# A change to a kernel

A Trainium2 kernel in Tile for eight cores. Each change is traced through the code before it is run; then its result is given, and at the end why.

## The inputs

From the reference program:

~~~python
kernel_name = 'mk_prb_d1_jaxref_r8_00089e'
~~~

The reference program's inputs, by name, type and shape, before any split over the cores:

~~~text
L0_attn_hidden_states: bfloat16 [4, 1024, 256]
L0_attn_W_in: bfloat16 [256, 4640]
L0_attn_b_in: bfloat16 [4640]
L0_attn_conv_w: bfloat16 [2560, 4]
L0_attn_conv_b: bfloat16 [2560]
L0_attn_A_log: bfloat16 [32]
L0_attn_D_param: bfloat16 [32]
L0_attn_dt_bias: bfloat16 [32]
L0_attn_norm_w: bfloat16 [2048]
L0_attn_W_out: bfloat16 [2048, 256]
L0_attn_b_out: bfloat16 [256]
L0_attn_mup_vector: bfloat16 [4640]
L0_ffn_W_router: bfloat16 [8, 256]
L0_ffn_W_sgate: bfloat16 [1, 256]
L0_ffn_Ws_gate_up: bfloat16 [256, 1408]
L0_ffn_Ws_down: bfloat16 [704, 256]
L0_ffn_We_gate_up: bfloat16 [8, 256, 352]
L0_ffn_We_down: bfloat16 [8, 176, 256]
~~~

## The kernel

This version passes the check below. Parts that the changes do not touch are left out, as marked.

~~~python
import ml_dtypes
import numpy as np
from concourse import bass, mybir
from concourse.libnrt import (
    PhysicalAddress,
    get_dma_mask_from_physical,
    logical_to_physical_core_id,
)
ACT = mybir.ActivationFunctionType
OP = mybir.AluOpType
BF = mybir.dt.bfloat16
F32 = mybir.dt.float32
AX = mybir.AxisListType
NT = 4
T = 512
NJ = 20
NH = 32
NF = 17
BIG = 30000.0
LN88 = 4.4773368
K_SEG = 117
def input_shard_spec():
    return {"L0_attn_hidden_states": (("core_a", "core_b"), "hbm", None)}
def _consts():
    p = np.arange(128)
    ident = np.eye(128, dtype=np.float32)
    same = (p[:, None] // 64) == (p[None, :] // 64)
    upto = (same & (p[:, None] <= p[None, :])).astype(np.float32)
    after = (same & (p[:, None] > p[None, :])).astype(np.float32)
# ... lines 30 to 32 left out
    for gi in range(8):
# ... lines 34 to 36 left out
    ones = np.ones((128, 128), np.float32)
    id32 = (p[:, None] % 32 == np.arange(32)[None, :]).astype(np.float32)
    eye64 = (p[:, None] % 64 == np.arange(64)[None, :]).astype(np.float32)
# ... lines 40 to 42 left out
    for sp in range(3):
# ... lines 44 to 47 left out
    col = np.arange(1024)
    for sp in range(3):
# ... lines 50 to 53 left out
    return small.astype(ml_dtypes.bfloat16), r.astype(ml_dtypes.bfloat16)
def _peer(arm, rank):
    base = arm.logical - arm.logical % 8
    pa = PhysicalAddress.from_phys(
        logical_to_physical_core_id(base + rank, arm.node_id_4), node_id=arm.node_id_4
    )
    return pa, get_dma_mask_from_physical(arm.pa.phys, pa.phys)
def kernel(tc, ins, outs):
    nc = tc.nc
    ins = {k: t[tuple(slice(None) for _ in t.shape)] for k, t in ins.items()}
# ... lines 64 to 69 left out
    pools = []
    def open_pool(**kw):
        cm = kw.pop("kind")(**kw)
        pool = cm.__enter__()
        pools.append(cm)
        return pool
    sb = open_pool(kind=tc.sbuf_pool, name="sb", bufs=1)
    wk = open_pool(kind=tc.sbuf_pool, name="wk", bufs=2)
    cbp_pool = open_pool(kind=tc.sbuf_pool, name="cbpool", bufs=3)
    dr = open_pool(kind=tc.tile_pool, name="dr", bufs=1, space=bass.MemoryType.DRAM)
    mmp = open_pool(kind=tc.psum_pool, name="mmp", bufs=4)
    big = open_pool(kind=tc.psum_pool, name="big", bufs=1)
    def S(shape, dt, name, tag=None):
        return sb.tile(shape, dt, name=name, tag=tag or name)
    def PB(name, dt=F32, shape=(128, 512)):
        return mmp.tile(list(shape), dt, name=name, tag="mm")
    def BIGP(name):
        return big.tile([128, 4, 512], F32, name=name, tag="big")
    v, a, g, pe = nc.vector, nc.scalar, nc.gpsimd, nc.tensor
    x_sb = S([128, NT, 256], BF, "x_sb")
    nc.sync.dma_start(out=x_sb[:], in_=x_in[0].rearrange("(i p) d -> p i d", p=128))
    cst = S([128, small_np.shape[1]], BF, "cst")
    nc.scalar.dma_start(out=cst[:, 0:864], in_=small_dram[:, 0:864])
    ident = cst[:, 0:128]
    upto = cst[:, 128:256]
    after = cst[:, 256:384]
    ind = [cst[:, 384:512], cst[:, 512:640]]
    ones = cst[:, 640:768]
    id32 = cst[:, 768:800]
    eye64 = cst[:, 800:864]
# ... lines 100 to 102 left out
    winx = S([128, 2, 2592], BF, "winx", "D")
# ... lines 104 to 123 left out
    for n in range(4):
        nc.sync.dma_start(out=hv[:, n, :], in_=hsrc[n].partition_broadcast(128))
    for q in range(4):
        nc.sync.dma_start(
            out=winx[:, :, q * 512 : q * 512 + 512], in_=wv[:, :, 2048 + q * 512 : 2560 + q * 512]
        )
    cb = S([128, NJ, 32], BF, "cb")
    cbv = ins["L0_attn_conv_b"].rearrange("(j r q) -> r j q", r=4, q=32)
    for r in range(4):
        nc.sync.dma_start(out=cb[32 * r : 32 * r + 1, :, :], in_=cbv[r : r + 1, :, :])
    nc.sync.dma_start(out=cst[:, 864:2080], in_=small_dram[:, 864:2080])
    nc.sync.dma_start(out=hv[:, 4, :], in_=hsrc[4].partition_broadcast(128))
    bo = S([128, 256], BF, "bo")
    nc.sync.dma_start(out=bo[:], in_=ins["L0_attn_b_out"].partition_broadcast(128))
    wgu = S([128, 2, 2, 2112], BF, "wgu", "B")
    wg, wu = wgu[:, 0], wgu[:, 1]
    we = ins["L0_ffn_We_gate_up"]
    wsv = ins["L0_ffn_Ws_gate_up"]
    for k in range(2):
        ks = slice(k * 128, (k + 1) * 128)
        for dst, c0, s0 in ((wg, 0, 0), (wu, 176, 704)):
# ... lines 145 to 163 left out
    mv = S([128, NT, 2], F32, "mv")
    eps = S([128, 1], F32, "eps")
    g.memset(eps[:], 1e-5)
    rstd = S([128, NT], F32, "rstd")
    xn_b = wk.tile([128, 2, NT, 256], BF, name="xn_b", tag="gt")
    xn_hi, xn_lo = xn_b[:, 0], xn_b[:, 1]
    xnT = S([128, 2, T], BF, "xnT")
    xnTl = wk.tile([128, 2, T], BF, name="xnTl", tag="rb")
    xnTh = S([128, 2, 4], BF, "xnTh")
    g.memset(xnTh[:], 0.0)
    par = S([128, 1], F32, "par")
    for i in range(NT):
        st = wk.tile([128, 6], F32, name="bst", tag="bst")
        v.bn_stats(st[:], x_sb[:, i, :])
        v.bn_aggr(mv[:, i, :], st[:])
    a.activation(rstd[:], mv[:, :, 1], ACT.Sqrt, bias=eps[:, 0:1])
    v.reciprocal(rstd[:], rstd[:])
    for i in range(NT):
        v.tensor_scalar(xn_hi[:, i, :], x_sb[:, i, :], mv[:, i, 0:1], rstd[:, i : i + 1], OP.subtract, OP.mult)
    xf = wk.tile([128, NT, 256], F32, name="xf", tag="sq")
    for i in range(NT):
        g.tensor_scalar(xf[:, i, :], x_sb[:, i, :], mv[:, i, 0:1], rstd[:, i : i + 1], OP.subtract, OP.mult)
    g.tensor_tensor(xn_lo, xf[:], xn_hi, OP.subtract)
    order_eng = {mybir.EngineType.PE, mybir.EngineType.Activation}
    man = tc.manual_schedule(engines=order_eng)
    man.__enter__()
    warm = PB("warm")
    for _ in range(12):
        pe.matmul(warm[:], ident, cst[:, 0:512], start=True, stop=True)
    vecs = S([128, 88], F32, "vecs")
    tv = PB("tv", BF, (128, 88))
    pe.transpose(tv[:], vr[:], ident[0:88, 0:88])
    v.tensor_copy(vecs[:], tv[:])
    mup = vecs[:, 36:72]
    bx = vecs[:, 16:36]
    tw = PB("tw", BF, (128, 4, NJ))
    cwk = cw[:].rearrange("j (p k) -> j k p", k=4)
    for k in range(4):
        pe.transpose(tw[:, k, :], cwk[:, k, :], ident[0:NJ, 0:NJ])
    wconv = S([128, NJ, 4], F32, "wconv")
    v.tensor_tensor(
        wconv[:].rearrange("p j k -> p k j"), tw[:], mup[:, 16:36].unsqueeze(1).broadcast_to([128, 4, NJ]), OP.mult
    )
    diag = S([128, NJ * 4, 32], BF, "diag", "C")
    wcf = wconv[:].rearrange("p j k -> p (j k)")
    for eng, c0, c1 in ((v, 64, 80), (g, 0, 32), (g, 32, 64)):
        eng.tensor_tensor(
            diag[:, c0:c1, :],
            id32.unsqueeze(1).broadcast_to([128, c1 - c0, 32]),
            wcf[:, c0:c1].unsqueeze(2).broadcast_to([128, c1 - c0, 32]),
            OP.mult,
        )
    tp = PB("tp_hi", BF, (128, 2, T))
    for i in range(NT):
        for k in range(2):
            pe.transpose(tp[:, k, i * 128 : (i + 1) * 128], xn_hi[:, i, k * 128 : (k + 1) * 128], ident)
    v.tensor_copy(xnT[:, 0, :], tp[:, 0, :])
    a.copy(xnT[:, 1, :], tp[:, 1, :])
    xnl = S([128, 2, 4], BF, "xnl")
    v.tensor_copy(xnl[:], xnT[:, :, T - 4 : T])
    groups = [list(range(8))]
    with tc.collective(replica_groups=groups, shared_outs=[xnTh[:]], sems=1, stream="halo") as cc:
        for arm in tc.SwitchCoreId([mybir.EngineType.Pool], n=128):
# ... lines 227 to 229 left out
            if rank % 2 == 0:
                cc.remote_dma(
                    xnTh[:],
                    xnl[:],
                    remote_sem=cc.sems[0],
                    pid=pa.pnc,
                    routing_id=pa.rid,
                    dma_engine_mask=mask,
                )
            else:
                cc.wait_entry_barrier(synchronizes=[xnTh[:]])
                cc.wait_inc(cc.sems[0], bin(mask).count("1"), acquire=[xnTh[:]])
    twr = PB("twr", BF, (128, 2, 10))
    for k in range(2):
        pe.transpose(twr[:, k, 0:9], wr[:, k * 128 : (k + 1) * 128], ident[0:9, 0:9])
    wrT = S([128, 2, 10], BF, "wrT")
    v.tensor_copy(wrT[:, :, 0:9], twr[:, :, 0:9])
    bz = S([128, 16], F32, "bz")
    v.tensor_mul(bz[:], vecs[:, 0:16], mup[:, 0:16])
    xp = S([128, NJ, 516], BF, "xp", "A")
    x_tok = S([128, NT, NJ, 128], BF, "x_tok")
    def in_proj(j, on_act):
        ps = PB("inx")
        for k in range(2):
            pe.matmul(ps[:], winx[:, k, j * 128 : (j + 1) * 128], xnT[:, k, :], start=(k == 0), stop=(k == 1))
        if on_act:
            a.activation(xp[:, j, 4:516], ps[:], ACT.Identity, bias=bx[:, j : j + 1])
        else:
            v.tensor_scalar(xp[:, j, 4:516], ps[:], bx[:, j : j + 1], None, OP.add)
# ... lines 259 to 290 left out
    def split3(src, dsts, nm, shape):
        rem = src
        for n, d in enumerate(dsts):
            v.tensor_copy(d, rem)
            if n < 2:
                nr = wk.tile([128, 128], F32, name="rem" + nm, tag="rem")
                nrv = nr[:].rearrange("p (i h) -> p i h", i=shape)
                v.tensor_sub(nrv, rem, d)
                rem = nrv
    las = S([128, 3, NT, 32], BF, "las")
    split3(la[:], [las[:, n] for n in range(3)], "a", NT)
    for j in range(4, 16):
        in_proj(j, j % 2)
    halo = PB("halo", F32, (128, NJ, 4))
    for j in range(NJ):
        for k in range(2):
            pe.matmul(
                halo[:, j, 0:3],
                winx[:, k, j * 128 : (j + 1) * 128],
                xnTh[:, k, 1:4],
                start=(k == 0),
                stop=(k == 1),
            )
    hal = S([128, NJ, 3], F32, "hal")
    v.tensor_tensor(hal[:], halo[:, :, 0:3], bx.unsqueeze(2).broadcast_to([128, NJ, 3]), OP.add)
    v.tensor_scalar(xp[:, :, 1:4], hal[:], par[:, 0:1], None, OP.mult)
    sums = PB("sums", F32, (128, 4, 128))
    for m, mat in enumerate((upto, after, ind[0], ind[1])):
        for n in range(3):
# ... lines 320 to 326 left out
    esum = S([128, 4, NT, 32], F32, "esum")
# ... lines 328 to 360 left out
    msk = S([128, NT, 8], F32, "msk")
    v.tensor_tensor(msk[:], lg[:, :, 0:8], mx[:, :, 1:2].broadcast_to([128, NT, 8]), OP.is_ge)
    v.tensor_mul(msk[:], msk[:], ex[:, :, 0:8])
    v.tensor_tensor(cwt[:, :, 0:8], msk[:], sm[:, :, 0:1].broadcast_to([128, NT, 8]), OP.mult)
    v.tensor_copy(cwt[:, :, 8:9], sm[:, :, 1:2])
    wdec = S([128, NT, 32], BF, "wdec")
    v.tensor_tensor(wdec[:], esum[:, 1], dt[:], OP.mult)
    dec = S([128, 8, 8], F32, "dec")
    for r in range(4):
        v.tensor_copy(
            dec[32 * r : 32 * r + 32].rearrange("p (i c) g -> p c i g", c=2),
            esum[32 * r : 32 * r + 32, 2:4].rearrange("p c i (g r) -> p c i g r", r=4)[:, :, :, :, r],
        )
    pfin = S([128, 8, 8], F32, "pfin")
    g.memset(pfin[:, 7, :], 1.0)
    for n in range(6, -1, -1):
        g.tensor_tensor(pfin[:, n, :], pfin[:, n + 1, :], dec[:, n + 1, :], OP.mult)
    diagp = wk.tile([128, 8, 8, 32], BF, name="diagp", tag="sq")
    g.tensor_tensor(
        diagp[:].rearrange("p n g q -> p (n g) q"),
        id32.unsqueeze(1).broadcast_to([128, 64, 32]),
        pfin[:].rearrange("p n g -> p (n g)").unsqueeze(2).broadcast_to([128, 64, 32]),
        OP.mult,
    )
    cvb = BIGP("cvb")
    def conv_group(i, js, c0):
        w = len(js) * 32
        for r in range(4):
            pe.matmul(
                cvb[:, r, c0 : c0 + w],
                ones[32 * r : 32 * r + 1, :],
                cb[32 * r : 32 * r + 1, js[0] : js[0] + len(js), :],
                start=True,
                stop=False,
                skip_group_check=True,
            )
        for n, j in enumerate(js):
            for k in range(4):
                for r in range(4):
                    rs = slice(32 * r, 32 * r + 32)
                    pe.matmul(
                        cvb[:, r, c0 + n * 32 : c0 + n * 32 + 32],
                        xp[rs, j, 1 + k + i * 128 : 129 + k + i * 128],
                        diag[rs, j * 4 + k, :],
                        start=False,
                        stop=(k == 3),
                        skip_group_check=True,
                    )
        a.activation(
            x_tok[:, i, js[0] : js[0] + len(js), :].rearrange("p j (r q) -> p j r q", r=4),
            cvb[:, :, c0 : c0 + w].rearrange("p r (j q) -> p j r q", q=32),
            ACT.Silu,
        )
    for i in range(NT):
        conv_group(i, [16, 17, 18, 19], i * 128)
    cum = S([128, NT, 32], F32, "cum")
    v.tensor_copy(cum[:].rearrange("p i h -> p (i h)"), sums[:, 0, :])
    vt = S([128, NT, 32], F32, "vt")
    v.tensor_sub(vt[:], lnd[:], cum[:])
    vpad = wk.tile([128, NT, 2, 128], BF, name="vpad", tag="rb")
    v.tensor_copy(
        vpad[:].rearrange("p i f c -> p (i f) c"), vconst.unsqueeze(1).broadcast_to([128, 2 * NT, 128])
    )
    vpv = vpad[:].rearrange("p i f c -> p (i f) c")
# ... lines 425 to 434 left out
    scr2 = dr.tile([9, T], BF, name="scr2")
    nc.sync.dma_start(out=scr2[:], in_=cwT[:].rearrange("e i t -> e (i t)"))
    def gate_rows(j):
        t = cbp_pool.tile([128, T], BF, name="cbc", tag="cbc")
        q = j * 128
        end = min(q + 128, 2112)
        while q < end:
            e = min(q // 176, 8)
            nxt = end if e == 8 else min(end, (e + 1) * 176)
            nc.sync.dma_start(
                out=t[q - j * 128 : nxt - j * 128, :], in_=scr2[e, :].partition_broadcast(nxt - q)
            )
            q = nxt
        return t
# ... lines 449 to 458 left out
    scr = dr.tile([3, 32, NT, 2, 64], BF, name="scr")
    nc.sync.dma_start(out=scr[:].rearrange("n h i c t -> (n h) i (c t)"), in_=cumT[:])
    def seg_rows(i):
        for n in range(3):
            nc.sync.dma_start(
                out=rrs[i % 2][111 + 2 * n : 113 + 2 * n].rearrange("c f (h t) -> c (f h) t", t=64),
                in_=scr[n, :, i].rearrange("h c t -> c h t"),
            )
# ... lines 467 to 470 left out
    def ffn_up(j):
        m = min(128, 2112 - j * 128)
        ga = PB("ga")
        ua = PB("ua")
        for dst, w in ((ga, wg), (ua, wu)):
            for k in range(2):
                pe.matmul(dst[0:m, :], w[:, k, j * 128 : j * 128 + m], xnT[:, k, :], start=(k == 0), stop=(k == 1))
        cbc = gate[j] = gate_rows(j) if j <= 11 else gate[11]
        sg = wk.tile([128, 512], BF, name="sg", tag="sg")
        a.activation(sg[0:m, :], ga[0:m, :], ACT.Silu)
        v.tensor_mul(sg[0:m, :], sg[0:m, :], cbc[0:m, :])
        v.tensor_mul(hid[0:m, j, :], ua[0:m, :], sg[0:m, :])
    bc_ch = wk.tile([128, 4, T], BF, name="bc_ch", tag="gt")
    ce = S([128, NT, 8, 128], BF, "ce", "D")
    sloc = S([128, 2 * NT, 512], BF, "sloc")
    def chunk_states(i):
        bw = wk.tile([128, 8, 4, 32], BF, name="bw", tag="bw")
        v.tensor_tensor(
            bw[:],
            x_tok[:, i, 16:18, :].rearrange("p j (g s) -> p (j g) s", g=4).unsqueeze(2).broadcast_to([128, 8, 4, 32]),
            wdec[:, i].rearrange("p (g r) -> p g r", r=4).unsqueeze(3).broadcast_to([128, 8, 4, 32]),
            OP.mult,
        )
        sp = [PB("sp0"), PB("sp1")]
        for gi in range(8):
            for r in range(4):
                h = gi * 4 + r
                for c in range(2):
                    pe.matmul(
                        sp[c][32 * r : 32 * r + 32, gi * 64 : gi * 64 + 64],
                        bw[64 * c : 64 * c + 64, gi, r, :],
                        x_tok[64 * c : 64 * c + 64, i, h // 2, (h % 2) * 64 : (h % 2) * 64 + 64],
                        start=True,
                        stop=True,
                    )
        v.tensor_copy(sloc[:, 2 * i, :], sp[0][:])
        a.copy(sloc[:, 2 * i + 1, :], sp[1][:])
    def c_rows(i):
        bp = PB("bp", BF, (128, 4, 128))
        for n in range(4):
            pe.transpose(bp[:, n, :], x_tok[:, i, 16 + n, :], ident)
        v.tensor_copy(bc_ch[:, :, i * 128 : (i + 1) * 128], bp[:])
        ct = wk.tile([128, 8, 4, 32], BF, name="ct", tag="rb")
        g.tensor_tensor(
            ct[:],
            x_tok[:, i, 18:20, :].rearrange("p j (g s) -> p (j g) s", g=4).unsqueeze(2).broadcast_to([128, 8, 4, 32]),
            esum[:, 0, i].rearrange("p (g r) -> p g r", r=4).unsqueeze(3).broadcast_to([128, 8, 4, 32]),
            OP.mult,
        )
        return ct
    def c_scaled(i, ct):
        cp = PB("cp", BF, (128, 8, 128))
        for gi in range(8):
            pe.transpose(cp[:, gi, :], ct[:, gi].rearrange("p r s -> p (r s)"), ident)
        v.tensor_copy(ce[:, i], cp[:])
    cts = {}
    for i in range(NT):
        conv_group(i, list(range(0, 8)), 0)
        if i:
            chunk_states(i - 1)
        conv_group(i, list(range(8, 16)), 256)
        cts[i] = c_rows(i)
        if i:
            c_scaled(i - 1, cts[i - 1])
    ffn_up(0)
    chunk_states(3)
    c_scaled(3, cts[3])
    ffn_up(1)
    sfp = PB("sfp")
    for n in range(8):
        for gi in range(8):
            for r in range(4):
                rs = slice(32 * r, 32 * r + 32)
                pe.matmul(
                    sfp[rs, gi * 64 : gi * 64 + 64],
                    diagp[rs, n, gi, :],
                    sloc[rs, n, gi * 64 : gi * 64 + 64],
                    start=(n == 0 and gi == 0),
                    stop=(n == 7),
                    skip_group_check=True,
                )
    sfin = S([128, 512], BF, "sfin")
    a.copy(sfin[:], sfp[:])
    st0 = S([128, 512], BF, "st0")
    g.memset(st0[:], 0.0)
    sts = [st0] + [S([128, 512], BF, "st%d" % n) for n in range(1, 8)]
    with tc.collective(replica_groups=groups, shared_outs=[st0[:]], sems=1) as cc:
        for arm in tc.SwitchCoreId([mybir.EngineType.Pool], n=128):
            rank = arm.logical % 8
            pa, mask = _peer(arm, rank ^ 1)
            if rank % 2 == 0:
                cc.remote_dma(
                    st0[:], sfin[:], remote_sem=cc.sems[0], pid=pa.pnc, routing_id=pa.rid, dma_engine_mask=mask
                )
            else:
                cc.wait_entry_barrier(synchronizes=[st0[:]])
                cc.wait_inc(cc.sems[0], bin(mask).count("1"), acquire=[st0[:]])
    for n in range(7):
        tmp = wk.tile([128, 512], F32, name="rtmp", tag="rtmp")
        g.tensor_tensor(
            tmp[:].rearrange("p (g q) -> p g q", q=64),
            sts[n][:].rearrange("p (g q) -> p g q", q=64),
            dec[:, n, :].unsqueeze(2).broadcast_to([128, 8, 64]),
            OP.mult,
        )
        g.tensor_tensor(sts[n + 1][:], tmp[:], sloc[:, n, :], OP.add)
    sz = S([128, 16, T], BF, "sz", "A")
    def gate_z(j):
        zp = PB("zp")
        for k in range(2):
            pe.matmul(zp[:], winz[:, k, j * 128 : (j + 1) * 128], xnT[:, k, :], start=(k == 0), stop=(k == 1))
        a.activation(sz[:, j, :], zp[:], ACT.Silu, bias=bz[:, j : j + 1], scale=mup[:, j : j + 1])
    for j in range(16):
        if j + 2 < NF:
            ffn_up(j + 2)
        gate_z(j)
    wo = S([128, 16, 256], BF, "wo", "Z")
    nc.sync.dma_start(out=wo[:], in_=ins["L0_attn_W_out"].rearrange("(j p) d -> p j d", p=128))
    for j in range(16):
        v.tensor_scalar(wo[:, j, :], wo[:, j, :], vecs[:, 72 + j : 73 + j], None, OP.mult)
    dskip = S([128, NH, 64], BF, "dskip", "C")
    g.tensor_tensor(
        dskip[:],
        eye64.unsqueeze(1).broadcast_to([128, NH, 64]),
        hv[:, 4, :].unsqueeze(2).broadcast_to([128, NH, 64]),
        OP.mult,
    )
    cbp = BIGP("cbp")
    for i in range(NT):
        for c in range(2):
            t0 = i * 128 + c * 64
            for gh in range(2):
                for r in range(4):
                    rs = slice(32 * r, 32 * r + 32)
                    col = (i * 2 + gh) * 64
                    pe.matmul(
                        cbp[64 * c : 64 * c + 64, r, col : col + 64],
                        bc_ch[rs, gh, t0 : t0 + 64],
                        bc_ch[rs, 2 + gh, t0 : t0 + 64],
                        start=True,
                        stop=True,
                    )
    cbm = S([128, NT, 2, 4, 64], BF, "cbm")
    for i in range(NT):
        v.tensor_copy(
            cbm[:, i],
            cbp[:, :, i * 128 : (i + 1) * 128].rearrange("p r (f t) -> p f r t", f=2),
        )
    pools.pop().__exit__(None, None, None)
    half = open_pool(kind=tc.psum_pool, name="half", bufs=2)
    acc = S([128, NT, 256], F32, "acc")
    g.tensor_tensor(acc[:], x_sb[:], bo[:].unsqueeze(1).broadcast_to([128, NT, 256]), OP.add)
    mall = S([128, NT, NH, 64], BF, "mall", "B")
    mts = [mall[:, i] for i in range(NT)]
    def within(i):
        for qd in range(4):
            sgp = PB("sgp")
            pe.matmul(
                sgp[:],
                lt[0:K_SEG, i * 2 + qd // 2, :],
                rrs[i % 2][0:K_SEG, qd // 2, (qd % 2) * 512 : (qd % 2) * 512 + 512],
                start=True,
                stop=True,
            )
            ee = wk.tile([128, 512], BF, name="ee", tag="ee")
            a.activation(ee[:], sgp[:], ACT.Exp)
            v.tensor_tensor(
                mts[i][:, qd * 8 : qd * 8 + 8, :].rearrange("p (g r) t -> p g r t", r=4),
                ee[:].rearrange("p (g r t) -> p g r t", g=2, r=4),
                cbm[:, i, qd // 2, (qd % 2) * 2 : (qd % 2) * 2 + 2, :].unsqueeze(2).broadcast_to([128, 2, 4, 64]),
                OP.mult,
            )
        v.tensor_add(mts[i], mts[i], dskip[:])
        if i + 2 < NT:
            seg_rows(i + 2)
    def ffn_down(i):
        fp = PB("fp", F32, (128, 256))
        for j in range(NF):
            m = min(128, 2112 - j * 128)
            pe.matmul(
                fp[:], hid[0:m, j, i * 128 : (i + 1) * 128], wd[0:m, j, :], start=(j == 0), stop=(j == NF - 1)
            )
        v.tensor_tensor(acc[:, i, :], fp[:], acc[:, i, :], OP.add)
    gat = dr.tile([8, NT, 128, 256], BF, name="gat")
    zero = S([128, 256], BF, "zero")
    g.memset(zero[:], 0.0)
    nc.sync.dma_start(
        out=gat[:].rearrange("r i p d -> p (r i) d"), in_=zero[:].unsqueeze(1).broadcast_to([128, 32, 256])
    )
    osb = S([128, NT, 256], BF, "osb")
    def scan_half(i, f, gt, sq):
        mt = mts[i]
        yp = half.tile([128, 2, 512], F32, name="yp", tag="yp")
        for gi in range(8):
            for hh in range(2):
                h = gi * 4 + 2 * f + hh
                for c in range(2):
                    cs_ = slice(64 * c, 64 * c + 64)
                    pe.matmul(
                        yp[64 * hh : 64 * hh + 64, c, gi * 64 : gi * 64 + 64],
                        x_tok[cs_, i, h // 2, hh * 64 : hh * 64 + 64],
                        mt[cs_, h, :],
                        start=(gi == 0),
                        stop=False,
                        skip_group_check=True,
                    )
        for c in range(2):
            for gi in range(8):
                for hh in range(2):
                    r = 2 * f + hh
                    rs = slice(32 * r, 32 * r + 32)
                    pe.matmul(
                        yp[64 * hh : 64 * hh + 64, c, gi * 64 : gi * 64 + 64],
                        sts[2 * i + c][rs, gi * 64 : gi * 64 + 64],
                        ce[rs, i, gi, c * 64 : c * 64 + 64],
                        start=False,
                        stop=True,
                        skip_group_check=True,
                    )
        gv = gt[:].rearrange("p (g f) (c t) -> p f c g t", f=2, c=2)[:, f]
        zv = sz[:, :, i * 128 : (i + 1) * 128].rearrange("p (g f) (c t) -> p f c g t", f=2, c=2)[:, f]
        v.tensor_tensor(gv, yp[:].rearrange("p c (g t) -> p c g t", t=64), zv, OP.mult)
        fv = lambda t: t[:].rearrange("p (g f) t -> p f g t", f=2)[:, f]
        a.activation(fv(sq), fv(gt), ACT.Square)
    def scan_tiles():
        gt = wk.tile([128, 16, 128], BF, name="gt", tag="gt")
        sq = wk.tile([128, 16, 128], BF, name="sq", tag="sq")
        return gt, sq
    def scan_out(i):
        y = scan_tiles()
        scan_half(i, 0, *y)
        scan_half(i, 1, *y)
        return y
    def norm_out(i, gt, sq):
        vp = PB("vp", F32, (8, 128))
        for j in range(16):
            pe.matmul(vp[:], mean[:, j // 2, :], sq[:, j, :], start=(j == 0), stop=(j == 15))
        s8 = wk.tile([8, 128], F32, name="s8", tag="s8")
        a.activation(s8[:], vp[:], ACT.Sqrt, bias=eps[0:8, 0:1])
        rs8 = wk.tile([8, 128], BF, name="rs8", tag="rs8")
        with nc.allow_low_precision("the factor multiplies bf16 operands"):
            v.reciprocal(rs8[:], s8[:])
        rb = wk.tile([128, 8, 128], BF, name="rb", tag="rb")
        for q in range(2):
            rbp = PB("rbp", F32, (128, 4, 128))
            for n in range(4):
                pe.matmul(rbp[:, n, :], rows[:, 4 * q + n, :], rs8[:], start=True, stop=True)
            a.copy(rb[:, 4 * q : 4 * q + 4, :], rbp[:])
        yn = wk.tile([128, 16, 128], BF, name="yn", tag="sq")
        v.tensor_tensor(
            yn[:].rearrange("p (g f) t -> p g f t", f=2),
            gt[:].rearrange("p (g f) t -> p g f t", f=2),
            rb[:].unsqueeze(2).broadcast_to([128, 8, 2, 128]),
            OP.mult,
        )
        return yn
    ov = out.rearrange("b s d -> (b s) d").rearrange("(r i p) d -> i p r d", r=8, p=128)
    def project(cc, i, yn):
        op = PB("op", F32, (128, 256))
        for j in range(16):
            pe.matmul(op[:], yn[:, j, :], wo[:, j, :], start=(j == 0), stop=(j == 15))
        v.tensor_tensor(osb[:, i, :], op[:], acc[:, i, :], OP.add)
        for arm in tc.SwitchCoreId([mybir.EngineType.Pool], n=128):
            rank = arm.logical % 8
            if rank != 0:
                pa, mask = _peer(arm, 0)
                cc.remote_dma(
                    gat[rank, i],
                    osb[:, i, :],
                    remote_sem=cc.sems[i],
                    pid=pa.pnc,
                    routing_id=pa.rid,
                    dma_engine_mask=mask,
                )
            else:
                total = 0
                for src in range(1, 8):
                    base = arm.logical - rank
                    spa = logical_to_physical_core_id(base + src, arm.node_id_4)
                    total += bin(get_dma_mask_from_physical(spa, arm.pa.phys)).count("1")
                if i == 0:
                    cc.wait_entry_barrier(synchronizes=[gat[:]])
                cc.wait_inc(cc.sems[i], total, acquire=[gat[:, i]])
        nc.sync.dma_start(out=ov[i][:, 1:8, :], in_=gat[1:8, i].rearrange("r p d -> p r d"))
        nc.sync.dma_start(out=ov[i][:, 0, :], in_=osb[:, i, :])
    with tc.collective(replica_groups=groups, shared_outs=[gat[:]], sems=NT, stream="gather") as cc:
        y = {}
        within(0)
        within(1)
        ffn_down(0)
        y[0] = scan_out(0)
        within(2)
        ffn_down(1)
        within(3)
        y[1] = scan_out(1)
        yn = norm_out(0, *y[0])
        ffn_down(2)
        y[2] = scan_out(2)
        project(cc, 0, yn)
        yn = norm_out(1, *y[1])
        ffn_down(3)
        y[3] = scan_out(3)
        project(cc, 1, yn)
        yn = norm_out(2, *y[2])
        project(cc, 2, yn)
        yn = norm_out(3, *y[3])
        project(cc, 3, yn)
    man.__exit__(None, None, None)
    for cm in reversed(pools):
        cm.__exit__(None, None, None)
~~~

## The check

Each version is built for the chip and then run in the instruction-level simulator with its race detector on. The run must end, and the outputs must be finite and agree with the reference within bounds. A version can fail by a data race, a semaphore race, a deadlock, NaN or inf, wrong values, a read of memory that it has not written, or a refusal by the build. The simulator fills memory that was never written with NaN and refuses most reads of bytes that still belong to an earlier tile. Tile gives a tile its slot at its first write; tiles of one tag take their slots in the order in which the code first writes them, while other ready work may be reordered; a deadlock over slots is found when the kernel is built. The race detector takes semaphore waits and drains, with what follows from them, as order. Queue order serves between TensorE's matmuls and transposes, except in the row-tile case below; on another engine it does not order a compute instruction's write after an earlier compute instruction's read, whatever the distance. It also counts as data races, when nothing orders them, two engines on one PSUM bank and 32-partition quadrant, reads included; two matmuls from different row tiles of one tiling mode into one bank and quadrant; and two Pool instructions in which different Q7 cores both read or both write the same 16 partitions, the cores being counted from each operand's start partition. A wait on an engine's compute instruction covers its earlier compute instructions. Most reads of SBUF or PSUM bytes last written under another tensor's name are refused, padding included.

## Change 1, to the kernel above

~~~diff
--- before.py
+++ after.py
@@ -78,13 +78,13 @@
     cbp_pool = open_pool(kind=tc.sbuf_pool, name="cbpool", bufs=3)
     dr = open_pool(kind=tc.tile_pool, name="dr", bufs=1, space=bass.MemoryType.DRAM)
     mmp = open_pool(kind=tc.psum_pool, name="mmp", bufs=4)
-    big = open_pool(kind=tc.psum_pool, name="big", bufs=1)
+    half = open_pool(kind=tc.psum_pool, name="half", bufs=2)
     def S(shape, dt, name, tag=None):
         return sb.tile(shape, dt, name=name, tag=tag or name)
     def PB(name, dt=F32, shape=(128, 512)):
         return mmp.tile(list(shape), dt, name=name, tag="mm")
-    def BIGP(name):
-        return big.tile([128, 4, 512], F32, name=name, tag="big")
+    def PAIR(name):
+        return half.tile([128, 2, 512], F32, name=name, tag="pair")
     v, a, g, pe = nc.vector, nc.scalar, nc.gpsimd, nc.tensor
     x_sb = S([128, NT, 256], BF, "x_sb")
     nc.sync.dma_start(out=x_sb[:], in_=x_in[0].rearrange("(i p) d -> p i d", p=128))
@@ -127,10 +127,10 @@
         nc.sync.dma_start(
             out=winx[:, :, q * 512 : q * 512 + 512], in_=wv[:, :, 2048 + q * 512 : 2560 + q * 512]
         )
-    cb = S([128, NJ, 32], BF, "cb")
-    cbv = ins["L0_attn_conv_b"].rearrange("(j r q) -> r j q", r=4, q=32)
-    for r in range(4):
-        nc.sync.dma_start(out=cb[32 * r : 32 * r + 1, :, :], in_=cbv[r : r + 1, :, :])
+    cb = S([128, NJ, 64], BF, "cb")
+    cbv = ins["L0_attn_conv_b"].rearrange("(j r q) -> r j q", r=2, q=64)
+    for r in range(2):
+        nc.sync.dma_start(out=cb[64 * r : 64 * r + 1, :, :], in_=cbv[r : r + 1, :, :])
     nc.sync.dma_start(out=cst[:, 864:2080], in_=small_dram[:, 864:2080])
     nc.sync.dma_start(out=hv[:, 4, :], in_=hsrc[4].partition_broadcast(128))
     bo = S([128, 256], BF, "bo")
@@ -180,11 +180,7 @@
     v.reciprocal(rstd[:], rstd[:])
     for i in range(NT):
         v.tensor_scalar(xn_hi[:, i, :], x_sb[:, i, :], mv[:, i, 0:1], rstd[:, i : i + 1], OP.subtract, OP.mult)
-    xf = wk.tile([128, NT, 256], F32, name="xf", tag="sq")
-    for i in range(NT):
-        g.tensor_scalar(xf[:, i, :], x_sb[:, i, :], mv[:, i, 0:1], rstd[:, i : i + 1], OP.subtract, OP.mult)
-    g.tensor_tensor(xn_lo, xf[:], xn_hi, OP.subtract)
-    order_eng = {mybir.EngineType.PE, mybir.EngineType.Activation}
+    order_eng = {mybir.EngineType.PE, mybir.EngineType.Activation, mybir.EngineType.Pool}
     man = tc.manual_schedule(engines=order_eng)
     man.__enter__()
     warm = PB("warm")
@@ -204,13 +200,13 @@
     v.tensor_tensor(
         wconv[:].rearrange("p j k -> p k j"), tw[:], mup[:, 16:36].unsqueeze(1).broadcast_to([128, 4, NJ]), OP.mult
     )
-    diag = S([128, NJ * 4, 32], BF, "diag", "C")
+    diag = S([128, NJ * 4, 64], BF, "diag", "C")
     wcf = wconv[:].rearrange("p j k -> p (j k)")
-    for eng, c0, c1 in ((v, 64, 80), (g, 0, 32), (g, 32, 64)):
+    def conv_taps(eng, c0, c1):
         eng.tensor_tensor(
             diag[:, c0:c1, :],
-            id32.unsqueeze(1).broadcast_to([128, c1 - c0, 32]),
-            wcf[:, c0:c1].unsqueeze(2).broadcast_to([128, c1 - c0, 32]),
+            eye64.unsqueeze(1).broadcast_to([128, c1 - c0, 64]),
+            wcf[:, c0:c1].unsqueeze(2).broadcast_to([128, c1 - c0, 64]),
             OP.mult,
         )
     tp = PB("tp_hi", BF, (128, 2, T))
@@ -239,6 +235,13 @@
             else:
                 cc.wait_entry_barrier(synchronizes=[xnTh[:]])
                 cc.wait_inc(cc.sems[0], bin(mask).count("1"), acquire=[xnTh[:]])
+    conv_taps(v, 64, 80)
+    conv_taps(g, 0, 32)
+    xf = wk.tile([128, NT, 256], F32, name="xf", tag="sq")
+    for i in range(NT):
+        g.tensor_scalar(xf[:, i, :], x_sb[:, i, :], mv[:, i, 0:1], rstd[:, i : i + 1], OP.subtract, OP.mult)
+    g.tensor_tensor(xn_lo, xf[:], xn_hi, OP.subtract)
+    conv_taps(g, 32, 64)
     twr = PB("twr", BF, (128, 2, 10))
     for k in range(2):
         pe.transpose(twr[:, k, 0:9], wr[:, k * 128 : (k + 1) * 128], ident[0:9, 0:9])
@@ -301,19 +304,6 @@
     split3(la[:], [las[:, n] for n in range(3)], "a", NT)
     for j in range(4, 16):
         in_proj(j, j % 2)
-    halo = PB("halo", F32, (128, NJ, 4))
-    for j in range(NJ):
-        for k in range(2):
-            pe.matmul(
-                halo[:, j, 0:3],
-                winx[:, k, j * 128 : (j + 1) * 128],
-                xnTh[:, k, 1:4],
-                start=(k == 0),
-                stop=(k == 1),
-            )
-    hal = S([128, NJ, 3], F32, "hal")
-    v.tensor_tensor(hal[:], halo[:, :, 0:3], bx.unsqueeze(2).broadcast_to([128, NJ, 3]), OP.add)
-    v.tensor_scalar(xp[:, :, 1:4], hal[:], par[:, 0:1], None, OP.mult)
     sums = PB("sums", F32, (128, 4, 128))
     for m, mat in enumerate((upto, after, ind[0], ind[1])):
         for n in range(3):
@@ -365,41 +355,48 @@
     v.tensor_copy(cwt[:, :, 8:9], sm[:, :, 1:2])
     wdec = S([128, NT, 32], BF, "wdec")
     v.tensor_tensor(wdec[:], esum[:, 1], dt[:], OP.mult)
+    halo = PB("halo", F32, (128, NJ, 4))
+    for j in range(NJ):
+        for k in range(2):
+            pe.matmul(
+                halo[:, j, 0:3],
+                winx[:, k, j * 128 : (j + 1) * 128],
+                xnTh[:, k, 1:4],
+                start=(k == 0),
+                stop=(k == 1),
+            )
+    hal = S([128, NJ, 3], F32, "hal")
+    v.tensor_tensor(hal[:], halo[:, :, 0:3], bx.unsqueeze(2).broadcast_to([128, NJ, 3]), OP.add)
+    v.tensor_scalar(xp[:, :, 1:4], hal[:], par[:, 0:1], None, OP.mult)
     dec = S([128, 8, 8], F32, "dec")
-    for r in range(4):
-        v.tensor_copy(
-            dec[32 * r : 32 * r + 32].rearrange("p (i c) g -> p c i g", c=2),
-            esum[32 * r : 32 * r + 32, 2:4].rearrange("p c i (g r) -> p c i g r", r=4)[:, :, :, :, r],
-        )
-    pfin = S([128, 8, 8], F32, "pfin")
-    g.memset(pfin[:, 7, :], 1.0)
-    for n in range(6, -1, -1):
-        g.tensor_tensor(pfin[:, n, :], pfin[:, n + 1, :], dec[:, n + 1, :], OP.mult)
-    diagp = wk.tile([128, 8, 8, 32], BF, name="diagp", tag="sq")
-    g.tensor_tensor(
-        diagp[:].rearrange("p n g q -> p (n g) q"),
-        id32.unsqueeze(1).broadcast_to([128, 64, 32]),
-        pfin[:].rearrange("p n g -> p (n g)").unsqueeze(2).broadcast_to([128, 64, 32]),
-        OP.mult,
-    )
-    cvb = BIGP("cvb")
-    def conv_group(i, js, c0):
-        w = len(js) * 32
-        for r in range(4):
+    for q in range(4):
+        for c in range(2):
+            v.tensor_copy(
+                dec[32 * q : 32 * q + 32].rearrange("p (i c) (f r) -> p c i f r", c=2, f=2)[:, c],
+                esum[32 * q : 32 * q + 32, 2 + c].rearrange("p i (f q r) -> p q i f r", f=2, q=4)[:, q],
+            )
+    dcum = S([128, 8, 8], F32, "dcum")
+    g.tensor_copy(dcum[:, 1, :], dec[:, 0, :])
+    for n in range(2, 8):
+        g.tensor_tensor(dcum[:, n, :], dcum[:, n - 1, :], dec[:, n - 1, :], OP.mult)
+    def conv_group(i, js):
+        cv = PAIR("cv")
+        w = len(js) * 64
+        for r in range(2):
             pe.matmul(
-                cvb[:, r, c0 : c0 + w],
-                ones[32 * r : 32 * r + 1, :],
-                cb[32 * r : 32 * r + 1, js[0] : js[0] + len(js), :],
+                cv[:, r, 0:w],
+                ones[64 * r : 64 * r + 1, :],
+                cb[64 * r : 64 * r + 1, js[0] : js[0] + len(js), :],
                 start=True,
                 stop=False,
                 skip_group_check=True,
             )
         for n, j in enumerate(js):
             for k in range(4):
-                for r in range(4):
-                    rs = slice(32 * r, 32 * r + 32)
+                for r in range(2):
+                    rs = slice(64 * r, 64 * r + 64)
                     pe.matmul(
-                        cvb[:, r, c0 + n * 32 : c0 + n * 32 + 32],
+                        cv[:, r, n * 64 : n * 64 + 64],
                         xp[rs, j, 1 + k + i * 128 : 129 + k + i * 128],
                         diag[rs, j * 4 + k, :],
                         start=False,
@@ -407,12 +404,12 @@
                         skip_group_check=True,
                     )
         a.activation(
-            x_tok[:, i, js[0] : js[0] + len(js), :].rearrange("p j (r q) -> p j r q", r=4),
-            cvb[:, :, c0 : c0 + w].rearrange("p r (j q) -> p j r q", q=32),
+            x_tok[:, i, js[0] : js[0] + len(js), :].rearrange("p j (r q) -> p j r q", r=2),
+            cv[:, :, 0:w].rearrange("p r (j q) -> p j r q", q=64),
             ACT.Silu,
         )
     for i in range(NT):
-        conv_group(i, [16, 17, 18, 19], i * 128)
+        conv_group(i, [16, 17, 18, 19])
     cum = S([128, NT, 32], F32, "cum")
     v.tensor_copy(cum[:].rearrange("p i h -> p (i h)"), sums[:, 0, :])
     vt = S([128, NT, 32], F32, "vt")
@@ -482,98 +479,103 @@
         v.tensor_mul(hid[0:m, j, :], ua[0:m, :], sg[0:m, :])
     bc_ch = wk.tile([128, 4, T], BF, name="bc_ch", tag="gt")
     ce = S([128, NT, 8, 128], BF, "ce", "D")
-    sloc = S([128, 2 * NT, 512], BF, "sloc")
-    def chunk_states(i):
-        bw = wk.tile([128, 8, 4, 32], BF, name="bw", tag="bw")
+    st = S([128, 9, 512], BF, "st")
+    def blocks(t):
+        return t.rearrange("p (b q) -> p b q", q=64)
+    def per_block(t):
+        return t.unsqueeze(2).broadcast_to([128, 8, 64])
+    def weighted(i):
+        xw = wk.tile([128, 32, 64], BF, name="xw", tag="sq")
         v.tensor_tensor(
-            bw[:],
-            x_tok[:, i, 16:18, :].rearrange("p j (g s) -> p (j g) s", g=4).unsqueeze(2).broadcast_to([128, 8, 4, 32]),
-            wdec[:, i].rearrange("p (g r) -> p g r", r=4).unsqueeze(3).broadcast_to([128, 8, 4, 32]),
+            xw[:],
+            x_tok[:, i, 0:16, :].rearrange("p j (h q) -> p (j h) q", h=2),
+            wdec[:, i].unsqueeze(2).broadcast_to([128, 32, 64]),
             OP.mult,
         )
+        return xw
+    def chunk_states(i, xw):
         sp = [PB("sp0"), PB("sp1")]
-        for gi in range(8):
-            for r in range(4):
-                h = gi * 4 + r
+        for f in range(2):
+            for q in range(4):
+                gi = 4 * f + q
                 for c in range(2):
                     pe.matmul(
-                        sp[c][32 * r : 32 * r + 32, gi * 64 : gi * 64 + 64],
-                        bw[64 * c : 64 * c + 64, gi, r, :],
-                        x_tok[64 * c : 64 * c + 64, i, h // 2, (h % 2) * 64 : (h % 2) * 64 + 64],
+                        sp[c][32 * q : 32 * q + 32, f * 256 : f * 256 + 256],
+                        x_tok[64 * c : 64 * c + 64, i, 16 + f, 32 * q : 32 * q + 32],
+                        xw[64 * c : 64 * c + 64, gi * 4 : gi * 4 + 4, :],
                         start=True,
                         stop=True,
                     )
-        v.tensor_copy(sloc[:, 2 * i, :], sp[0][:])
-        a.copy(sloc[:, 2 * i + 1, :], sp[1][:])
+        for c in range(2):
+            n = 2 * i + c
+            if n == 0:
+                v.tensor_copy(st[:, 1, :], sp[0][:])
+            else:
+                tmp = wk.tile([128, 512], F32, name="rtmp", tag="rtmp")
+                g.tensor_tensor(blocks(tmp[:]), blocks(st[:, n, :]), per_block(dec[:, n, :]), OP.mult)
+                v.tensor_tensor(st[:, n + 1, :], sp[c][:], tmp[:], OP.add)
     def c_rows(i):
         bp = PB("bp", BF, (128, 4, 128))
         for n in range(4):
             pe.transpose(bp[:, n, :], x_tok[:, i, 16 + n, :], ident)
         v.tensor_copy(bc_ch[:, :, i * 128 : (i + 1) * 128], bp[:])
-        ct = wk.tile([128, 8, 4, 32], BF, name="ct", tag="rb")
-        g.tensor_tensor(
-            ct[:],
-            x_tok[:, i, 18:20, :].rearrange("p j (g s) -> p (j g) s", g=4).unsqueeze(2).broadcast_to([128, 8, 4, 32]),
-            esum[:, 0, i].rearrange("p (g r) -> p g r", r=4).unsqueeze(3).broadcast_to([128, 8, 4, 32]),
-            OP.mult,
-        )
+        ct = wk.tile([128, 2, 4, 4, 32], BF, name="ct", tag="rb")
+        for f in range(2):
+            g.tensor_tensor(
+                ct[:, f],
+                x_tok[:, i, 18 + f, :].rearrange("p (q s) -> p q s", q=4).unsqueeze(1).broadcast_to([128, 4, 4, 32]),
+                esum[:, 0, i]
+                .rearrange("p (f q r) -> p f r q", f=2, q=4)[:, f]
+                .unsqueeze(3)
+                .broadcast_to([128, 4, 4, 32]),
+                OP.mult,
+            )
         return ct
     def c_scaled(i, ct):
         cp = PB("cp", BF, (128, 8, 128))
-        for gi in range(8):
-            pe.transpose(cp[:, gi, :], ct[:, gi].rearrange("p r s -> p (r s)"), ident)
+        ctv = ct[:].rearrange("p f r q s -> p (f r) (q s)")
+        for b in range(8):
+            pe.transpose(cp[:, b, :], ctv[:, b, :], ident)
         v.tensor_copy(ce[:, i], cp[:])
-    cts = {}
-    for i in range(NT):
-        conv_group(i, list(range(0, 8)), 0)
-        if i:
-            chunk_states(i - 1)
-        conv_group(i, list(range(8, 16)), 256)
+    g.memset(st[:, 0, :], 0.0)
+    cts, xws = {}, {}
+    up = 0
+    for i in range(NT):
+        conv_group(i, list(range(0, 8)))
         cts[i] = c_rows(i)
+        ffn_up(2 * i)
+        conv_group(i, list(range(8, 16)))
         if i:
             c_scaled(i - 1, cts[i - 1])
-    ffn_up(0)
-    chunk_states(3)
+        ffn_up(2 * i + 1)
+        xws[i] = weighted(i)
+        if i:
+            chunk_states(i - 1, xws[i - 1])
+    ffn_up(8)
+    chunk_states(3, xws[3])
     c_scaled(3, cts[3])
-    ffn_up(1)
-    sfp = PB("sfp")
-    for n in range(8):
-        for gi in range(8):
-            for r in range(4):
-                rs = slice(32 * r, 32 * r + 32)
-                pe.matmul(
-                    sfp[rs, gi * 64 : gi * 64 + 64],
-                    diagp[rs, n, gi, :],
-                    sloc[rs, n, gi * 64 : gi * 64 + 64],
-                    start=(n == 0 and gi == 0),
-                    stop=(n == 7),
-                    skip_group_check=True,
-                )
-    sfin = S([128, 512], BF, "sfin")
-    a.copy(sfin[:], sfp[:])
-    st0 = S([128, 512], BF, "st0")
-    g.memset(st0[:], 0.0)
-    sts = [st0] + [S([128, 512], BF, "st%d" % n) for n in range(1, 8)]
-    with tc.collective(replica_groups=groups, shared_outs=[st0[:]], sems=1) as cc:
+    with tc.collective(replica_groups=groups, shared_outs=[st[:]], sems=1) as cc:
         for arm in tc.SwitchCoreId([mybir.EngineType.Pool], n=128):
             rank = arm.logical % 8
             pa, mask = _peer(arm, rank ^ 1)
             if rank % 2 == 0:
                 cc.remote_dma(
-                    st0[:], sfin[:], remote_sem=cc.sems[0], pid=pa.pnc, routing_id=pa.rid, dma_engine_mask=mask
+                    st[:, 0, :],
+                    st[:, 8, :],
+                    remote_sem=cc.sems[0],
+                    pid=pa.pnc,
+                    routing_id=pa.rid,
+                    dma_engine_mask=mask,
                 )
             else:
-                cc.wait_entry_barrier(synchronizes=[st0[:]])
-                cc.wait_inc(cc.sems[0], bin(mask).count("1"), acquire=[st0[:]])
-    for n in range(7):
+                cc.wait_entry_barrier(synchronizes=[st[:, 0, :]])
+                cc.wait_inc(cc.sems[0], bin(mask).count("1"), acquire=[st[:, 0, :]])
+    for n in range(1, 8):
         tmp = wk.tile([128, 512], F32, name="rtmp", tag="rtmp")
-        g.tensor_tensor(
-            tmp[:].rearrange("p (g q) -> p g q", q=64),
-            sts[n][:].rearrange("p (g q) -> p g q", q=64),
-            dec[:, n, :].unsqueeze(2).broadcast_to([128, 8, 64]),
-            OP.mult,
-        )
-        g.tensor_tensor(sts[n + 1][:], tmp[:], sloc[:, n, :], OP.add)
+        g.tensor_tensor(blocks(tmp[:]), blocks(st[:, 0, :]), per_block(dcum[:, n, :]), OP.mult)
+        g.tensor_tensor(st[:, n, :], st[:, n, :], tmp[:], OP.add)
+    for j in range(9, NF):
+        ffn_up(j)
     sz = S([128, 16, T], BF, "sz", "A")
     def gate_z(j):
         zp = PB("zp")
@@ -581,8 +583,6 @@
             pe.matmul(zp[:], winz[:, k, j * 128 : (j + 1) * 128], xnT[:, k, :], start=(k == 0), stop=(k == 1))
         a.activation(sz[:, j, :], zp[:], ACT.Silu, bias=bz[:, j : j + 1], scale=mup[:, j : j + 1])
     for j in range(16):
-        if j + 2 < NF:
-            ffn_up(j + 2)
         gate_z(j)
     wo = S([128, 16, 256], BF, "wo", "Z")
     nc.sync.dma_start(out=wo[:], in_=ins["L0_attn_W_out"].rearrange("(j p) d -> p j d", p=128))
@@ -595,7 +595,7 @@
         hv[:, 4, :].unsqueeze(2).broadcast_to([128, NH, 64]),
         OP.mult,
     )
-    cbp = BIGP("cbp")
+    cbp = [PAIR("cbp"), PAIR("cbp")]
     for i in range(NT):
         for c in range(2):
             t0 = i * 128 + c * 64
@@ -604,7 +604,7 @@
                     rs = slice(32 * r, 32 * r + 32)
                     col = (i * 2 + gh) * 64
                     pe.matmul(
-                        cbp[64 * c : 64 * c + 64, r, col : col + 64],
+                        cbp[r // 2][64 * c : 64 * c + 64, r % 2, col : col + 64],
                         bc_ch[rs, gh, t0 : t0 + 64],
                         bc_ch[rs, 2 + gh, t0 : t0 + 64],
                         start=True,
@@ -612,12 +612,11 @@
                     )
     cbm = S([128, NT, 2, 4, 64], BF, "cbm")
     for i in range(NT):
-        v.tensor_copy(
-            cbm[:, i],
-            cbp[:, :, i * 128 : (i + 1) * 128].rearrange("p r (f t) -> p f r t", f=2),
-        )
-    pools.pop().__exit__(None, None, None)
-    half = open_pool(kind=tc.psum_pool, name="half", bufs=2)
+        for r2 in range(2):
+            v.tensor_copy(
+                cbm[:, i, :, 2 * r2 : 2 * r2 + 2, :],
+                cbp[r2][:, :, i * 128 : (i + 1) * 128].rearrange("p r (f t) -> p f r t", f=2),
+            )
     acc = S([128, NT, 256], F32, "acc")
     g.tensor_tensor(acc[:], x_sb[:], bo[:].unsqueeze(1).broadcast_to([128, NT, 256]), OP.add)
     mall = S([128, NT, NH, 64], BF, "mall", "B")
@@ -660,7 +659,7 @@
     osb = S([128, NT, 256], BF, "osb")
     def scan_half(i, f, gt, sq):
         mt = mts[i]
-        yp = half.tile([128, 2, 512], F32, name="yp", tag="yp")
+        yp = PAIR("yp")
         for gi in range(8):
             for hh in range(2):
                 h = gi * 4 + 2 * f + hh
@@ -674,19 +673,21 @@
                         stop=False,
                         skip_group_check=True,
                     )
-        for c in range(2):
-            for gi in range(8):
-                for hh in range(2):
-                    r = 2 * f + hh
-                    rs = slice(32 * r, 32 * r + 32)
-                    pe.matmul(
-                        yp[64 * hh : 64 * hh + 64, c, gi * 64 : gi * 64 + 64],
-                        sts[2 * i + c][rs, gi * 64 : gi * 64 + 64],
-                        ce[rs, i, gi, c * 64 : c * 64 + 64],
-                        start=False,
-                        stop=True,
-                        skip_group_check=True,
-                    )
+        for gh in range(2):
+            for k in range(2):
+                for m in range(2):
+                    for q in range(4):
+                        hh, c = (q + k) % 2, (q // 2 + m) % 2
+                        gi, b = 4 * gh + q, 4 * gh + 2 * f + hh
+                        rs = slice(32 * q, 32 * q + 32)
+                        pe.matmul(
+                            yp[64 * hh : 64 * hh + 64, c, gi * 64 : gi * 64 + 64],
+                            st[rs, 2 * i + c, b * 64 : b * 64 + 64],
+                            ce[rs, i, b, c * 64 : c * 64 + 64],
+                            start=False,
+                            stop=True,
+                            skip_group_check=True,
+                        )
         gv = gt[:].rearrange("p (g f) (c t) -> p f c g t", f=2, c=2)[:, f]
         zv = sz[:, :, i * 128 : (i + 1) * 128].rearrange("p (g f) (c t) -> p f c g t", f=2, c=2)[:, f]
         v.tensor_tensor(gv, yp[:].rearrange("p c (g t) -> p c g t", t=64), zv, OP.mult)
@@ -701,7 +702,7 @@
         scan_half(i, 0, *y)
         scan_half(i, 1, *y)
         return y
-    def norm_out(i, gt, sq):
+    def variance(i, gt, sq):
         vp = PB("vp", F32, (8, 128))
         for j in range(16):
             pe.matmul(vp[:], mean[:, j // 2, :], sq[:, j, :], start=(j == 0), stop=(j == 15))
@@ -710,6 +711,8 @@
         rs8 = wk.tile([8, 128], BF, name="rs8", tag="rs8")
         with nc.allow_low_precision("the factor multiplies bf16 operands"):
             v.reciprocal(rs8[:], s8[:])
+        return gt, rs8
+    def normalize(i, gt, rs8):
         rb = wk.tile([128, 8, 128], BF, name="rb", tag="rb")
         for q in range(2):
             rbp = PB("rbp", F32, (128, 4, 128))
@@ -754,27 +757,30 @@
         nc.sync.dma_start(out=ov[i][:, 1:8, :], in_=gat[1:8, i].rearrange("r p d -> p r d"))
         nc.sync.dma_start(out=ov[i][:, 0, :], in_=osb[:, i, :])
     with tc.collective(replica_groups=groups, shared_outs=[gat[:]], sems=NT, stream="gather") as cc:
-        y = {}
         within(0)
         within(1)
+        y0 = scan_out(0)
+        within(2)
         ffn_down(0)
-        y[0] = scan_out(0)
-        within(2)
+        within(3)
+        y1 = scan_out(1)
+        n0 = variance(0, *y0)
         ffn_down(1)
-        within(3)
-        y[1] = scan_out(1)
-        yn = norm_out(0, *y[0])
+        yn0 = normalize(0, *n0)
+        n1 = variance(1, *y1)
+        y2 = scan_out(2)
+        project(cc, 0, yn0)
+        yn1 = normalize(1, *n1)
         ffn_down(2)
-        y[2] = scan_out(2)
-        project(cc, 0, yn)
-        yn = norm_out(1, *y[1])
+        n2 = variance(2, *y2)
+        y3 = scan_out(3)
+        project(cc, 1, yn1)
+        yn2 = normalize(2, *n2)
         ffn_down(3)
-        y[3] = scan_out(3)
-        project(cc, 1, yn)
-        yn = norm_out(2, *y[2])
-        project(cc, 2, yn)
-        yn = norm_out(3, *y[3])
-        project(cc, 3, yn)
+        n3 = variance(3, *y3)
+        project(cc, 2, yn2)
+        yn3 = normalize(3, *n3)
+        project(cc, 3, yn3)
     man.__exit__(None, None, None)
     for cm in reversed(pools):
         cm.__exit__(None, None, None)
~~~

### Trace

1. Hunks in order.
- Pools: `big` (one 4-bank slot) becomes `half` (tag "pair", two 2-bank slots).
- `cb` becomes [128, 20, 64], loaded at partitions 0 and 64.
- `xf`/`xn_lo` move after the halo collective, and Pool joins `order_eng`.
- `diag` becomes 64 wide (tag "C") and is built by `conv_taps`.
- The `halo` block moves after `wdec`.
- `dec` gets a new head layout, `pfin`/`diagp` go, and `dcum` comes.
- `conv_group` uses 64-row tiles and `PAIR("cv")`.
- `sloc`, `sts`, `sfin` and `sfp` become `st[128, 9, 512]`; `bw` becomes `xw` (tag "sq"); `ct`/`ce` are relaid.
- `ffn_up` calls move among the conv groups and before `gate_z`.
- The state collective shares `st`.
- `cbp` becomes two pairs.
- `scan_half`'s state matmuls get new loops.
- `norm_out` splits, and the final order changes.

2. PSUM space. `mm` holds 4 banks and "pair" 2 x 2 banks, so 8 in all. Before it was 4 + 4. It fits exactly. `cbp` takes both pair slots, and `cbm` copies free them before `yp` in code order.

3. SBUF space. `diag` grows by 5120 bytes and `cb` by 1280; `st` adds 9216. Gone are `sloc` 8192, eight states 8192, `sfin` 1024 and `bw` 2 x 2048. Net use falls.

4. Convolution. Is the bias in the right place? "(j r q)" with r=2, q=64 gives channel 128j+64r+q, and the activation writes "(r q)" with r=2, so they agree. For eight j, `w` is 512 fp32, one bank; for `[16, 17, 18, 19]` it is 256. Bank r receives data matmuls only from rows 64r, and the K=1 bias starts at the same partition 64r. The start flag clears the bank for all its columns before the taps accumulate. No two data row tiles share a bank here.

5. Pool in code order. Can it wait on something later? Its first collective needs `xnl`, written above it. `conv_taps(g, ...)`, `xf` and `xn_lo` need earlier tiles. The second collective sends `st[:, 8, :]`, whose last producer is `v.tensor_tensor(st[:, n + 1, :], sp[c][:], tmp[:], OP.add)` with n=7, above it. Each printed dependency points backwards in the code.

6. Slots of tag "sq": xf, xw0, xw1, xw2, xw3, sq0, sq1, yn0, sq2, yn1, sq3, yn2, yn3, two at a time. At i=2 `weighted(2)` needs xw0 free; `chunk_states(0, xws[0])` ended i=1. sq2 needs sq1, read by `variance(1)` before `scan_out(2)`. yn1 needs yn0, read by `project(cc, 0, yn0)` before it. sq3 needs sq2, read by `variance(2)`. yn2 follows `project(cc, 1, yn1)`, and yn3 follows `variance(3)`. Tag "gt": gt2 follows `normalize(0)`, gt3 follows `normalize(1)`. Tag "rb": ct2 follows `c_scaled(0)`, ct3 follows `c_scaled(1)`. No cycle appears.

7. State layout. Output partition 32q, columns f*256 + r*64, holds head (4f+q)*4+r. `x_tok[..., 16 + f, 32 * q : 32 * q + 32]` is group 4f+q, and `xw` heads gi*4 to gi*4+3 match. `dec` takes `"p i (f q r) -> p q i f r"` at q, giving the same head. `ct` arranges (f r)(q s), so `ce` block 4f+r at rows 32q matches.

8. Recurrence. st1 = local chunk 0; st2 = dec1*st1 + local; st8 is the final state from zero. `dcum[1]` = dec0 and `dcum[7]` = dec0 through dec6, the factor for `st[:, 0, :]` in state 7. `dcum[:, 0]` is never written, and `range(1, 8)` never reads it.

9. The collective. The peer writes slot 0 while the sender reads slot 8. Slot 0 is initialized by `g.memset(st[:, 0, :], 0.0)`; the odd core's `acquire=[st[:, 0, :]]` precedes the correction loop. The slots are disjoint, and slot 8 is not rewritten.

10. `chunk_states`: row tile 64c goes only to bank `sp[c]`. `cbp[r // 2][..., r % 2, ...]`: r = 0, 1, 2, 3 land in four separate banks. Each row tile keeps its own bank in both.

11. `scan_half`, state part. Before, `r = 2 * f + hh`, so one output half 64hh always came from one row tile. Now `rs = slice(32 * q, 32 * q + 32)` while `hh, c = (q + k) % 2, (q // 2 + m) % 2`. Do different q reach one bank and quadrant? For gh=0, k=0, m=0:
- q=0: hh 0, bank c=0; q=1: hh 1, c=0; q=2: hh 0, c=1; q=3: hh 1, c=1.

Those four are distinct. For m=1:
- q=0: hh 0, c=1; q=1: hh 1, c=1; q=2: hh 0, c=0; q=3: hh 1, c=0.

So q=2 of m=0 (rows 64–95) and q=0 of m=1 (rows 0–31) both write partitions 0–63 of bank c=1. Only the q=3 and q=0 pair boundary stands between: the two are two issues apart. Their columns differ (gi=2 against gi=0), but bank and quadrants are the same. For k=1, m=0, q=1 gives hh 0, c=0, where q=2 wrote in the previous round. In the last trip, gh=1, k=1, m=1, q=0 is hh 1, c=1, after q=2 wrote that place at m=0.

12. What orders these? All are K=32, M=64, hence one tiling mode, different row tiles. They write disjoint columns of one `yp`, and no other engine's read or semaphore wait lies between them. The Trainium skill's PSUM page states that different row tiles may not access one bank at the same time and that software must synchronise them; it measured the collision error for two such TensorE writes. Its TensorE page describes matmuls in different row groups running concurrently, so issue order does not separate them. The staggered loop spaces the conflicts without closing them. Tile gives two TensorE instructions queue order only, which does not serve across row tiles, and two slices of one `yp` with the same `c` share a bank. This pattern occurs in every `scan_half`, on every core.

13. The first part of `scan_half` uses rows 64c into bank c, so it has no such conflict. `variance` and `normalize` only split old code. Lines that declare `hid` are left out, so its slot is not judged. Parts of `_consts` are also left out; they do not touch step 11.

14. Weighing: the layout, recurrence, slots and space hold as printed. The state matmuls put different row tiles into one PSUM bank and quadrant with nothing but queue order between them, certain on every schedule. The forecast is a data race in `yp`, first met in `scan_half(0, 0, ...)`.

Verdict before the run: it fails with a data race (chance of passing: 12 in 100).

### Result

The version failed with a data race.

~~~text
concourse.bass_interp.WorkerRaceCondition: Worker process crashed during simulation: 3 (exit code 1)
Worker 3 raised bass_rust.PsumBankConflict: PSUM bank conflict (core 2): PE WRITE(yp_2378) and the earlier PE WRITE(yp_2378) both use PSUM bank 5, partitions 0-31, and nothing orders them: the earlier instruction is PE instruction #2300 and engine PE is only synchronized with PE instructions through #2222. PSUM collision: two Tensor Engine matmuls from different row tiles (stationary operands at SBUF partitions 64 and 0, tiling mode 32x64) write the same PSUM bank quadrant (partitions 0-63 and 0-63) without ordering. The PE array runs different row tiles of one tiling mode concurrently; on trn [cut]
Prior Instruction I-2413 :  PE Matmult out=[dt.float32@yp_2378_set+640:[[1024, 64], [1, 64]]] in=[dt.bfloat16@ce_1014_set+262208:[[4096, 32], [1, 64]], dt.bfloat16@st_1015_set+295424:[[4608, 32], [1, 64]]] start_tensor_calc=False stop_tensor_calc=True tile_size=(32, 64) tile_position=(64, 0) ldweights=False  layer=timed_kernel
Current Instruction I-2415 :  PE Matmult out=[dt.float32@yp_2378_set+512:[[1024, 64], [1, 64]]] in=[dt.bfloat16@ce_1014_set+64:[[4096, 32], [1, 64]], dt.bfloat16@st_1015_set+512:[[4608, 32], [1, 64]]] start_tensor_calc=False stop_tensor_calc=True tile_size=(32, 64) tile_position=(0, 0) ldweights=False  layer=timed_kernel
Prior Instruction Traceback:
File "kernel.py", line 762, in kernel
y0 = scan_out(0)
File "kernel.py", line 702, in scan_out
scan_half(i, 0, *y)
File "kernel.py", line 683, in scan_half
pe.matmul(
~~~

## Trying a fix

Steps 11 and 12 found it: PE #2300 (I-2413, rows 64, `yp` offset 640) is q=2 at m=0; I-2415 (rows 0, offset 512) is q=0 at m=1. Both write bank 5, partitions 0-63. The cut message reports synchronization only through #2222.

~~~diff
--- before.py
+++ after.py
@@ -654,4 +654,6 @@
     zero = S([128, 256], BF, "zero")
     g.memset(zero[:], 0.0)
+    cez = S([128, 2, 2, 4, 128], BF, "cez")
+    g.memset(cez[:], 0.0)
     nc.sync.dma_start(
         out=gat[:].rearrange("r i p d -> p (r i) d"), in_=zero[:].unsqueeze(1).broadcast_to([128, 32, 256])
@@ -674,19 +676,21 @@
                         skip_group_check=True,
                     )
-        for gh in range(2):
-            for k in range(2):
-                for m in range(2):
-                    for q in range(4):
-                        hh, c = (q + k) % 2, (q // 2 + m) % 2
-                        gi, b = 4 * gh + q, 4 * gh + 2 * f + hh
-                        rs = slice(32 * q, 32 * q + 32)
-                        pe.matmul(
-                            yp[64 * hh : 64 * hh + 64, c, gi * 64 : gi * 64 + 64],
-                            st[rs, 2 * i + c, b * 64 : b * 64 + 64],
-                            ce[rs, i, b, c * 64 : c * 64 + 64],
-                            start=False,
-                            stop=True,
-                            skip_group_check=True,
-                        )
+        for q in range(4):
+            rs = slice(32 * q, 32 * q + 32)
+            for gh in range(2):
+                b = 4 * gh + 2 * f
+                v.tensor_copy(cez[rs, gh, :, q, :], ce[rs, i, b : b + 2, :])
+        for c in range(2):
+            for gh in range(2):
+                for hh in range(2):
+                    b = 4 * gh + 2 * f + hh
+                    pe.matmul(
+                        yp[64 * hh : 64 * hh + 64, c, gh * 256 : gh * 256 + 256],
+                        st[:, 2 * i + c, b * 64 : b * 64 + 64],
+                        cez[:, gh, hh, :, c * 64 : c * 64 + 64],
+                        start=False,
+                        stop=True,
+                        skip_group_check=True,
+                    )
         gv = gt[:].rearrange("p (g f) (c t) -> p f c g t", f=2, c=2)[:, f]
         zv = sz[:, :, i * 128 : (i + 1) * 128].rearrange("p (g f) (c t) -> p f c g t", f=2, c=2)[:, f]
~~~

Every state matmul now spans all 128 rows, so no two row tiles share a bank; zeros outside each diagonal block keep the four groups apart, and columns gh*256 + q*64 equal gi*64. `cez` adds 4096 bytes per partition, against about 5888 freed by the change. Its reuse is ordered by tracked dependencies. Remaining risks are a fault hidden behind this one, such as the wider `shared_outs=[st[:]]`, and bf16 error in the recurrence; both seem smaller. Chance of passing: 77 in 100.

The patched version passed the check.

The run confirms that the patched version passes in the simulator; it was not run on a chip. The patch cures the fault: each state matmul spans all 128 rows, so no row tiles share a bank and quadrant there. It gives up the four separate 32-row tiles, adds `cez`, and makes each half's fill wait for the previous half's state matmuls. The layout of `st` and `ce` stays. The 5888 bytes count printed tiles only.

## Why change 1 failed

The rule, from the Trainium skill's PSUM page: two row tiles of one tiling mode may not write one bank and quadrant unordered, even in disjoint columns. Before the change `r = 2 * f + hh` gave each output half of a `yp` a single row tile among its state matmuls. A run on a chip can fail too: the page measured error 1004 at four or more fp32 columns, and these have 64.

The trace in hindsight. The forecast was right. Steps 11 and 12 decided it, and both hold: the pair, its bank and the tiling mode are the ones reported, in the `scan_half(0, 0, ...)` that step 14 named.

The left-out lines on `hid` and `_consts` did not carry the verdict. The patched version keeps the head layout, the collective over `st`, the `dcum` correction and the two-bank pairs, and it passes, so the doubts on those close there for the simulator.

To carry over. When a change moves which index selects the row tile of small-K matmuls, list the row tile, bank and quadrant of all the issues that no wait separates: two row tiles of one tiling mode must not write one bank and quadrant with only queue order between them, even in disjoint columns.
